# A change to a kernel

A Trainium2 kernel in raw Bass. Each change is traced through the code before it is run; then its result is given, and at the end why.

## The inputs

From the reference program:

~~~python
kernel_name = 'mk_hybrid_d2_jaxref_r8_4de81f'
~~~

The reference program's inputs, by name, type and shape:

~~~text
L0_attn_a_x: float32 [8, 256, 128]
L0_attn_a_W_r: float32 [128, 128]
L0_attn_a_b_r: float32 [128]
L0_attn_a_W_k: float32 [128, 128]
L0_attn_a_b_k: float32 [128]
L0_attn_a_W_v: float32 [128, 128]
L0_attn_a_b_v: float32 [128]
L0_attn_a_W_g: float32 [128, 128]
L0_attn_a_b_g: float32 [128]
L0_attn_a_W_o: float32 [128, 128]
L0_attn_a_b_o: float32 [128]
L0_attn_a_decay: float32 [16, 1, 1]
L0_attn_a_eta: float32 [16, 1, 1]
L0_attn_a_time_mix_r: float32 [1, 1, 128]
L0_attn_a_time_mix_k: float32 [1, 1, 128]
L0_attn_a_time_mix_v: float32 [1, 1, 128]
L0_attn_a_time_mix_g: float32 [1, 1, 128]
L0_attn_a_gn_weight: float32 [128]
L0_attn_a_gn_bias: float32 [128]
L0_attn_b_Wq: float32 [128, 512]
L0_attn_b_bq: float32 [512]
L0_attn_b_Wk: float32 [128, 128]
L0_attn_b_bk: float32 [128]
L0_attn_b_Wv: float32 [128, 512]
L0_attn_b_bv: float32 [512]
L0_attn_b_sink_scalars: float32 [64, 1, 1]
L0_attn_b_v_nulls: float32 [64, 8]
L0_attn_b_Wo: float32 [128, 128]
L0_attn_b_bo: float32 [128]
L0_ffn_Wqkv: float32 [6, 128, 3072]
L0_ffn_q_scale: float32 [6, 64]
L0_ffn_k_scale: float32 [6, 64]
L0_ffn_Wo: float32 [6, 1024, 128]
L0_ffn_ln_g: float32 [6, 128]
L0_ffn_ln_b: float32 [6, 128]
L0_ffn_W1: float32 [6, 128, 682]
L0_ffn_b1: float32 [6, 682]
L0_ffn_W2: float32 [6, 341, 128]
L0_ffn_b2: float32 [6, 128]
L1_attn_a_Wz: float32 [128, 128]
L1_attn_a_bz: float32 [128]
L1_attn_a_Wza: float32 [128, 128]
L1_attn_a_bza: float32 [128]
L1_attn_a_Wy: float32 [128, 128]
L1_attn_a_by: float32 [128]
L1_attn_a_Wya: float32 [128, 128]
L1_attn_a_bya: float32 [128]
L1_attn_a_norm_w: float32 [128]
L1_attn_a_lc_re: float32 [128]
L1_attn_a_lc_im: float32 [128]
L1_attn_b_wq: float32 [128, 128]
L1_attn_b_wk: float32 [128, 128]
L1_attn_b_wv: float32 [128, 128]
L1_attn_b_wo: float32 [128, 128]
L1_ffn_Wq: float32 [128, 128]
L1_ffn_Wk: float32 [128, 128]
L1_ffn_Wv: float32 [128, 128]
L1_ffn_Wo: float32 [128, 128]
L1_ffn_Wff: float32 [128, 128]
~~~

## The kernel

This version passes the check below. Parts that the changes do not touch are left out, as marked.

~~~python
from contextlib import ExitStack
import numpy as np
import concourse.bass as bass
from concourse import mybir
F32 = mybir.dt.float32
BF16 = mybir.dt.bfloat16
ALU = mybir.AluOpType
ACT = mybir.ActivationFunctionType
AX_X = mybir.AxisListType.X
ds = bass.ds
P = 128
B, T, C = 8, 256, 128
N = B * T
CH = 512
NCH = N // CH
DEPTH, FH, FD = 6, 16, 64
WIN = 32
INNER = FH * FD
PAIRS = FH // 2
DI = int(C * 4 * 2 / 3)
DIM = [min(P, DI - P * m) for m in range(-(-DI // P))]
UNITS_IN_BODY = 2
TILES = 2 * UNITS_IN_BODY
BODIES = B // UNITS_IN_BODY
NEG = -1.0e30
INPUTS = {}
def nth(turn, per_turn, j):
    return turn * per_turn + j + 1
def rotary_constants():
# ... lines 30 to 36 left out
    scale = base[None, :] ** power[:, None]
    scale = np.concatenate([scale, scale], -1)
# ... lines 39 to 49 left out
    first = m.copy()
# ... lines 51 to 83 left out
def program(nc, d, out, parts=ALL):
    ctx = ExitStack()
    with ctx:
# ... lines 87 to 95 left out
            def take(self, cols):
                got = arena[:, self.at:self.at + cols]
                self.at += cols
                assert self.at <= arena_cols, self.at
                return got
        XO = sb("XO", N)
        XN = sb("XN", N)
# ... lines 103 to 105 left out
        PS = ctx.enter_context(nc.psum_tensor("PS", [P, 8, CH], F32))
# ... lines 107 to 127 left out
        KT = [attn.take(PAIRS * (WIN + T)).rearrange("p (m t) -> p m t", m=PAIRS) for _ in range(UNITS_IN_BODY)]
        V = [attn.take(INNER) for _ in range(TILES)]
# ... lines 130 to 153 left out
        ln_scaled = sem("ln_scaled")
# ... lines 155 to 195 left out
        def wait_alone(eng, semaphore, count):
            if not isinstance(count, int):
                count = eng.compute_val(count)
            eng.wait_ge(phase_end, 0)
            eng.wait_ge(semaphore, count)
# ... lines 201 to 258 left out
        def ln_vector(dve, n, src, dst, gain=None):
# ... lines 260 to 262 left out
            def scale(c):
# ... lines 264 to 289 left out
        def fa_tensor(pe, call, n0):
# ... lines 291 to 326 left out
            def scores(g, tt, s):
                uu, par = divmod(tt, 2)
                if s == 0:
                    wait_alone(pe, turned_copied, nth(g, TURN_PER, place_qk(tt, 3)) + 2)
                    wait_alone(pe, mask_ready, nth(g, TILES, tt))
                for m in range(PAIRS):
                    for w in range(4):
                        at = par * P + w * WIN
                        last = pe.matmul(PS[w * WIN:(w + 1) * WIN, SCORE + s, m * FD:(m + 1) * FD],
                                         qT[s * FD:(s + 1) * FD, m, w * WIN:(w + 1) * WIN],
                                         KT[uu % 2][s * FD:(s + 1) * FD, m, at:at + 2 * WIN],
                                         start=False, stop=True, skip_group_check=True)
                last.then_inc(scores_ready, 1)
# ... lines 340 to 348 left out
            def heads(g, tt, half, final):
                par = tt % 2
                if half == 0:
                    pe.wait_ge(turned_copied, nth(g, TURN_PER, place_probs(tt, 1, final)) + 2)
                    pe.wait_ge(o_copied, nth(g, HEAD_PER, head_index(tt, 1)))
                    wait_alone(pe, vw_ready[par], nth(g, 2, tt // 2) * (16 * VW_COPIES[par]))
                for m in range(half * PAIRS // 2, (half + 1) * PAIRS // 2):
                    for w in range(4):
                        for s in range(2):
                            rows = slice(s * FD, (s + 1) * FD)
                            at = (m // 2) * P + w * WIN
                            last = pe.matmul(PS[(m % 2) * FD:(m % 2 + 1) * FD, HEAD + head_index(tt, s) % 2, at:at + WIN],
                                             VW[par][rows, w, m * FD:(m + 1) * FD], PT[rows, m, w * WIN:(w + 1) * WIN],
                                             start=True, stop=True)
                            if m == PAIRS - 1 and w == 3:
                                last.then_inc(o_ready, 1)
            def project(run, b, uu, half):
                g = run * BODIES + b
                n = 5 * uu + 4
                if half == 0:
                    if b == 0 and uu == 0:
                        pe.wait_ge(wo_loaded, (run + 1) * LOADS_WO)
                    pe.wait_ge(o_copied, nth(g, HEAD_PER, n))
                else:
                    pe.wait_ge(o_copied, nth(g, HEAD_PER, n - 1) + 2)
                for m in range(half * PAIRS // 2, (half + 1) * PAIRS // 2):
                    last = pe.matmul(PS[:, HEAD + n % 2, 0:T], Wo[:, m, :], AT[uu][:, m, :],
                                     start=(m == 0), stop=(m == PAIRS - 1))
                if half == 1:
                    last.then_inc(o_ready, 1)
# ... lines 379 to 630 left out
        def fa_scalar(act, call, n0):
# ... lines 632 to 662 left out
            def copy_turned(g, tt, c):
# ... lines 664 to 667 left out
                to = qT[:, m, :] if c < 2 else KT[uu % 2][:, m, WIN + par * P:WIN + (par + 1) * P]
                act.activation(to, PS[:, TURN + n % 2, :].rearrange("p (m t) -> p m t", m=4), ACT.Copy)\
                   .then_inc(turned_copied, 1)
            def exps(g, tt):
                act.wait_ge(scores_read, nth(g, TILES, tt) + 1)
                act.activation(E, sm, ACT.Exp).then_inc(exp_ready, 1)
            def write_mask(g, tt):
                S = PS[:, SCORE:SCORE + 2, :].rearrange("p s (m e) -> p (s m) e", e=FD)
# ... lines 676 to 691 left out
            def copy_projected(g, uu):
                n = 5 * uu + 4
                act.wait_ge(o_ready, nth(g, HEAD_PER, n))
                act.wait_ge(stream_added, nth(g, UNITS_IN_BODY, uu))
                act.activation(ysb, PS[:, HEAD + n % 2, 0:T], ACT.Copy).then_inc(o_copied, 1)
            M = len(DIM)
            def shift(g, b):
                at = (b - 1) % BODIES * CH
                act.wait_ge(stream_added, nth(g - 1, UNITS_IN_BODY, 1) + 1)
                act.activation(fx[0:64, :], XT[0:64, at:at + CH], ACT.Copy)
                act.activation(fx[64:128, :].rearrange("p (b t) -> p b t", t=T)[:, :, 1:T],
                               XT[64:128, at:at + CH].rearrange("p (b t) -> p b t", t=T)[:, :, 0:T - 1], ACT.Copy)\
                   .then_inc(shifted, 1)
# ... lines 705 to 712 left out
            def copy_gate(g, m, bank):
                act.wait_ge(up_ready, nth(g - 1, 2 * M, m))
                act.activation(gl[0:DIM[m], m, :], PS[0:DIM[m], QKV + bank, :], ACT.Identity,
                               bias=fvec[0:DIM[m], 3 + m:4 + m]).then_inc(gate_copied, 1)
# ... lines 717 to 800 left out
        def fa_vector(dve, call, n0):
            h3 = lambda a: a.rearrange("p (h e) -> p h e", e=FD)
            def softmax_shift(g, tt):
                S = PS[:, SCORE:SCORE + 2, :].rearrange("p s (m e) -> p (s m) e", e=FD)
# ... lines 805 to 809 left out
            def softmax_norm(g, tt, probs_turned):
# ... lines 811 to 816 left out
                rc = sst[:, 2, :].rearrange("p (s m o) -> p s m o", s=2, o=1).broadcast_to([P, 2, PAIRS, FD])
# ... lines 818 to 832 left out
            def add_stream(g, b, uu):
                at = slice((b * UNITS_IN_BODY + uu) * T, (b * UNITS_IN_BODY + uu + 1) * T)
# ... lines 835 to 848 left out
            def gated(g, m, bank):
                rows = slice(0, DIM[m])
# ... lines 851 to 854 left out
            def add_down(g, b, j, bank):
                at = (b - 1) % BODIES * CH + j * T
# ... lines 857 to 904 left out
        def fa_gpsimd(pool, call):
# ... lines 906 to 912 left out
            def rotate(g, tt, qk_turned):
                par = tt % 2
                for k in range(2):
                    part = slice(k * INNER, (k + 1) * INNER)
                    heads = lambda a: a[:, part].rearrange("p (h e) -> p h e", e=FD)
# ... lines 918 to 921 left out
                    halves = lambda a: a.rearrange("p h (s e) -> p h s e", s=2)
# ... lines 923 to 969 left out
        def ffn_sync(sp, call, K):
# ... lines 971 to 987 left out
            def windows(g, tt, first):
# ... lines 989 to 992 left out
                for w in range(4):
                    for half in range(2):
                        at = w + half - 1
                        if at < 0 and par == 0:
                            continue
                        fr = V[tt][at * WIN:(at + 1) * WIN, :] if at >= 0 else V[tt - 1][3 * WIN:4 * WIN, :]
                        for s in range(2):
                            rows = slice(s * FD + half * WIN, s * FD + (half + 1) * WIN)
# ... lines 1001 to 1210 left out
        def a0_scalar(act, n0):
# ... lines 1212 to 1218 left out
            for k in range(4):
                for c in range(NCH):
                    act.wait_ge(s_proj, k * NCH + c + 1)
                    bank = PS[:, (k % 2) * 4 + c, :]
                    to = chunk(a0_out[:, k * N:(k + 1) * N], c) if k < 3 else chunk(a0_G, c)
                    act.activation(to, bank, ACT.Sigmoid if k in (0, 3) else ACT.Identity,
                                   bias=a0_vec[:, 4 + k:5 + k]).then_inc(s_act, 1)
# ... lines 1226 to 1229 left out
            act.activation(a0_rn, a0_rn, ACT.Exp, bias=eps[:, 1:2], scale=-0.5).then_inc(s_rn, 1)
            act.wait_ge(s_unit, 5)
            with act.Fori(0, T // STEPS) as turn:
                for q in range(STEPS):
# ... lines 1234 to 1240 left out
                    act.activation(a0_small[:, 1:2], a0_small[:, 0:1], ACT.Ln, bias=eps[:, 3:4],
                                   scale=1.0 / MAX_NORM2).then_inc(scan_norm, 1)
# ... lines 1243 to 1245 left out
                    act.activation(a0_F[:, ds(g + 1, 1)], a0_small[:, 2:3], ACT.Exp, scale=-0.5).then_inc(scan_norm, 1)
            act.wait_ge(s_stat, 9)
            act.activation(a0_small[:, 42:43], a0_small[:, 41:42], ACT.Ln, bias=eps[:, 0:1]).then_inc(s_rn, 1)
            act.wait_ge(s_rn, 3)
            act.activation(a0_small[:, 43:44], a0_small[:, 42:43], ACT.Exp, scale=-0.5).then_inc(s_rn, 1)
        def a0_tensor(pe, n0):
            ln_tensor(pe, n0, XO)
            for k in range(4):
                pe.wait_ge(s_mix, k + 1)
                for c in range(NCH):
                    if k >= 2:
                        pe.wait_ge(s_act, (k - 2) * NCH + c + 1)
                    if k == 0 and c == 0:
                        pe.wait_ge(ln_scaled, (n0 + 1) * NCH)
# ... lines 1260 to 1298 left out
        def a1_tensor(pe, n0):
            ln_tensor(pe, n0, XO)
            pe.wait_ge(a1_loaded, 16 * 6)
            pe.wait_ge(ln_scaled, (n0 + 1) * NCH)
            for k in range(3):
                for c in range(NCH):
                    if k == 2:
                        pe.wait_ge(a1_gate, c + 1)
                    pe.matmul(PS[:, (k % 2) * 4 + c, :], a1_w[k], chunk(XN, c), start=True, stop=True)\
# ... lines 1308 to 1314 left out
        def a1_scalar(act, n0):
            ln_scalar(act, n0)
            for k, of in ((0, 0), (1, 2)):
                for c in range(NCH):
# ... lines 1319 to 1321 left out
                    act.activation(chunk(a1_S, c), PS[:, c, :], ACT.Sigmoid, bias=a1_vec[:, of:of + 1])\
                       .then_inc(a1_sigmoid, 1)
            log_exp_tables(act)
            for c in range(NCH):
# ... lines 1326 to 1329 left out
                act.activation(chunk(a1_S, c), PS[:, 4 + c, :], ACT.Ln, bias=eps[:, 2:3]).then_inc(a1_log, 1)
                act.wait_ge(a1_log, c + 1)
                act.activation(chunk(a1_S, c), chunk(a1_S, c), ACT.Exp, scale=-0.5).then_inc(a1_rms, 1)
        def a1_vector(dve, n0):
            ln_vector(dve, n0, XO, XN)
# ... lines 1335 to 1352 left out
            for k in range(2):
                table_of = lambda j: a1_tab[:, j:j + 1, :].broadcast_to([P, B, T])
# ... lines 1355 to 1362 left out
            cross = a1_cross.rearrange("p (o t) -> p o t", o=1).broadcast_to([P, CH // T, T])
# ... lines 1364 to 1379 left out
                dve.wait_ge(a1_y, c + 1)
                dve.tensor_tensor(chunk(XO, c), chunk(XO, c), chunk(a1_GY, c), ALU.add)
        SMALL = 16
        GROUPS, HEADS_IN_GROUP, GROUP = 4, 4, 32
        PAIRS8 = SMALL // 2
        hd = Space(0)
        hd_w = [hd.take(C) for _ in range(5)]
        hd_only = hd.take(HEADS_IN_GROUP)
        hd_x = hd.take(T)
        hd_q = hd.take(T)
        hd_k = hd.take(T)
        hd_m = [hd.take(T) for _ in range(HEADS_IN_GROUP)]
# ... lines 1392 to 1399 stand in the diff
        hd_y = hd.take(N)
        hd_loaded = sem("hd_loaded")
        hd_zeroed = sem("hd_zeroed")
        hd_entered = sem("hd_entered")
        hd_proj = sem("hd_proj")
        hd_projected = sem("hd_projected")
        hd_masked = sem("hd_masked")
        hd_scores = sem("hd_scores")
        hd_max = sem("hd_max")
        hd_bias = sem("hd_bias")
        hd_exp = sem("hd_exp")
        hd_recip = sem("hd_recip")
        hd_v_ready = sem("hd_v_ready")
        hd_out = sem("hd_out")
        hd_copied = sem("hd_copied")
        tail_lin = sem("tail_lin")
        tail_sq = sem("tail_sq")
        tail_sum = sem("tail_sum")
        tail_floor = sem("tail_floor")
        tail_log = sem("tail_log")
        tail_rn = sem("tail_rn")
        tail_z = sem("tail_z")
        tail_gelu = sem("tail_gelu")
        MIX_SCALE = float(1.0 / np.sqrt(np.float32(C)))
        def head_of(u, s):
            return 2 * (u % 2) + s, u // 2
        def mix_sync(sp):
# ... lines 1427 to 1478 stand in the diff
                    if k == 0 and c == 0:
                        pe.wait_ge(hd_copied, (run + 1) * B + 1)
                    if k == 1:
                        pe.wait_ge(tail_z, nth(n - 1, NCH, c))
                    pe.matmul(PS[:, c, :], hd_w[3 + k], chunk(hd_Z, c), start=True, stop=True).then_inc(tail_lin, 1)
# ... lines 1484 to 1528 stand in the diff
                    act.wait_ge(tail_lin, nth(n, NCH, c))
                    act.activation(chunk(hd_sq, c), PS[:, c, :], ACT.Square).then_inc(tail_sq, 1)
                for c in range(NCH):
                    act.wait_ge(tail_floor, nth(n, NCH, c))
                    act.activation(chunk(hd_rn, c), chunk(hd_rn, c), ACT.Ln, scale=float(C * 2 ** 24)).then_inc(tail_log, 1)
                    act.wait_ge(tail_log, nth(n, NCH, c))
                    act.activation(chunk(hd_rn, c), chunk(hd_rn, c), ACT.Exp, bias=eps[:, 1:2], scale=-0.5)\
                       .then_inc(tail_rn, 1)
# ... lines 1537 to 1586 stand in the diff
                    dve.wait_ge(tail_sum, nth(n, NCH, c))
                    dve.tensor_scalar(chunk(hd_rn, c), PS[:, 4 + c, :], 1e-24 / C, None, ALU.max).then_inc(tail_floor, 1)
                for c in range(NCH):
                    dve.wait_ge(tail_rn, nth(n, NCH, c))
                    dve.tensor_tensor(chunk(hd_Z, c), PS[:, c, :], chunk(hd_rn, c), ALU.mult).then_inc(tail_z, 1)
# ... lines 1592 to 1597 stand in the diff
        BLOCKS = 3 * P
        b1_s = [b1.take(2 * BLOCKS).rearrange("p (h j) -> p h j", h=2) for _ in range(2)]
        b1_e = [b1.take(2 * BLOCKS).rearrange("p (h j) -> p h j", h=2) for _ in range(2)]
        b1_t = [b1.take(2 * BLOCKS).rearrange("p (h j) -> p h j", h=2) for _ in range(2)]
        b1_added = sem("b1_added")
        b1_max = sem("b1_max")
        b1_sum = sem("b1_sum")
        b1_probs = sem("b1_probs")
        b1_turned = sem("b1_turned")
        b1_copied = sem("b1_copied")
        b1_lin = sem("b1_lin")
        B1_SCALE = float(1.0 / np.sqrt(8.0))
        ROW_BLOCKS = ((0, P), (P, BLOCKS))
        def b1_sync(sp):
            for k, name in enumerate(("wq", "wk", "wv", "wo")):
                sp.dma_start(hd_w[k], d[f"b1_{name}"]).then_inc(hd_loaded, 16)
            sp.dma_start(hd_only, d["c_only"]).then_inc(hd_loaded, 16)
            sp.dma_start(b1_mask, d["c_causal"]).then_inc(hd_loaded, 16)
        def b1_tensor(pe, run, n0):
            ln_tensor(pe, n0, XO)
            wait_alone(pe, hd_loaded, 16 * 6 * (run + 1))
            def project(g):
                pe.wait_ge(hd_entered, g + 1)
                for k in range(2):
                    last = pe.matmul(PS[:, 7, k * T:(k + 1) * T], hd_w[k], hd_x, start=True, stop=True)
                last.then_inc(hd_proj, 1)
            def batch(g, b, final):
                def scores(u):
                    if u >= 2:
                        wait_alone(pe, b1_added, nth(b, 2 * PAIRS8, 2 * (u - 2) + 1))
                    for q, lo, hi in ((0, 0, P), (P, P, BLOCKS)):
                        for s in range(2):
                            grp, v = head_of(u, s)
                            rows = slice(grp * GROUP, (grp + 1) * GROUP)
                            last = pe.matmul(PS[:, (u % 2) * 2 + s, lo:hi], hd_m[v][rows, q:q + P], b1_ks[rows, lo:hi],
                                             start=True, stop=True)
                    last.then_inc(hd_scores, 1)
                def turn(u):
# ... lines 1636 to 1638 left out
                    for s in range(2):
                        for k, at in enumerate((0, 2, 1)):
                            last = pe.transpose(PS[:, 4 + s, at * P:(at + 1) * P],
                                                b1_e[u % 2][:, s, k * P:(k + 1) * P], ident[:])
                    last.then_inc(b1_turned, 1)
                def heads(u):
                    pe.wait_ge(b1_copied, nth(b, PAIRS8, u))
                    if u == 0:
                        pe.wait_ge(hd_v_ready, (g + 1) * PAIRS8)
                    for t, q, lo, hi in ((0, 0, 0, T), (1, P, T, BLOCKS)):
                        for s in range(2):
                            grp, v = head_of(u, s)
                            rows = slice(grp * GROUP, (grp + 1) * GROUP)
                            at = grp * VGROUP + v * GROUP
                            last = pe.matmul(PS[rows, 6, q:T], hd_vm[:, t, at:at + GROUP], b1_t[u % 2][:, s, lo:hi],
                                             start=(v == 0 and t == 0), stop=(v == HEADS_IN_GROUP - 1 and t == 1),
                                             skip_group_check=True)
                    last.then_inc(hd_out, 1)
                wait_alone(pe, hd_masked, (g + 1) * HEADS_IN_GROUP)
                wait_alone(pe, hd_projected, g * 3 + 2)
                for t in range(2):
                    last = pe.matmul(PS[:, 7, t * C:(t + 1) * C], hd_x[:, t * P:(t + 1) * P], hd_w[2], start=True, stop=True)
                last.then_inc(hd_proj, 1)
                scores(0)
                scores(1)
                for u in range(PAIRS8):
                    if u + 2 < PAIRS8:
                        scores(u + 2)
                    turn(u)
                    if u > 0:
                        heads(u - 1)
                    if u == PAIRS8 - 3 and not final:
                        project(g + 1)
                heads(PAIRS8 - 1)
            project(run * B + 1)
            with pe.Fori(0, B - 1) as b:
                batch(run * B + b + 1, b, False)
            batch(run * B + B, B - 1, True)
            pe.wait_ge(hd_copied, (run + 1) * B + 1)
            for c in range(NCH):
                pe.matmul(PS[:, c, :], hd_w[3], chunk(hd_Z, c), start=True, stop=True).then_inc(b1_lin, 1)
        def b1_scalar(act, run, n0):
            ln_scalar(act, n0)
            wait_alone(act, ln_scaled, (n0 + 1) * NCH)
            def enter(g, b):
                act.wait_ge(hd_proj, g * 2)
                act.activation(hd_x, XN[:, ds(b * T, T)], ACT.Copy).then_inc(hd_entered, 1)
            def copy_projected(g):
                act.wait_ge(hd_proj, g * 2 + 1)
                act.wait_ge(hd_scores, g * PAIRS8)
                act.activation(b1_ks[:, 0:T], PS[:, 7, T:2 * T], ACT.Copy)
                act.activation(b1_ks[:, T:T + P], PS[:, 7, T:T + P], ACT.Copy).then_inc(hd_projected, 1)
                act.wait_ge(hd_masked, g * HEADS_IN_GROUP)
                act.activation(hd_q, PS[:, 7, 0:T], ACT.Copy).then_inc(hd_projected, 1)
            def batch(g, b, final):
                act.wait_ge(hd_proj, g * 2 + 2)
                act.wait_ge(hd_v_ready, g * PAIRS8)
                act.activation(hd_v, PS[:, 7, 0:2 * C].rearrange("p (t n) -> p t n", t=2), ACT.Copy)\
                   .then_inc(hd_projected, 1)
                if not final:
                    enter(g + 1, b + 1)
                def copy(u):
                    act.wait_ge(b1_turned, nth(b, PAIRS8, u))
                    if u >= 2:
                        act.wait_ge(hd_out, nth(g, PAIRS8, u - 2))
                    act.activation(b1_t[u % 2], PS[:, 4:6, 0:BLOCKS], ACT.Copy).then_inc(b1_copied, 1)
                for u in range(PAIRS8):
                    act.wait_ge(hd_bias, nth(g, PAIRS8, u))
                    if u >= 2:
                        act.wait_ge(b1_turned, nth(b, PAIRS8, u - 2))
                    for s in range(2):
                        for t, (lo, hi) in enumerate(ROW_BLOCKS):
                            st = hd_st[u % 2]
                            last = act.activation(b1_e[u % 2][:, s, lo:hi], b1_s[u % 2][:, s, lo:hi], ACT.Exp,
                                                  bias=st[:, 4 + 2 * t + s:5 + 2 * t + s], scale=B1_SCALE,
                                                  accum_out=st[:, 8 + 2 * t + s:9 + 2 * t + s])
                    last.then_inc(hd_exp, 1)
# ... lines 1716 to 1720 left out
                act.wait_ge(hd_out, (g + 1) * PAIRS8)
                act.activation(hd_Z[:, ds(b * T, T)], PS[:, 6, 0:T], ACT.Copy).then_inc(hd_copied, 1)
# ... lines 1723 to 1727 left out
        def b1_vector(dve, run, n0):
            ln_vector(dve, n0, XO, XN)
            dve.memset(hd_vm, 0.0).then_inc(hd_zeroed, 1)
            wait_alone(dve, hd_loaded, 16 * 6 * (run + 1))
            wait_alone(dve, hd_zeroed, run + 1)
            def mask(g):
                dve.wait_ge(hd_projected, g * 3 + 2)
                dve.wait_ge(hd_scores, g * PAIRS8)
                for v in range(HEADS_IN_GROUP):
                    dve.tensor_scalar(hd_m[v], hd_q, hd_only[:, v:v + 1], None, ALU.mult).then_inc(hd_masked, 1)
            def batch(g, b, final):
                dve.wait_ge(hd_projected, g * 3 + 3)
                dve.wait_ge(hd_out, g * PAIRS8)
                for t in range(2):
                    to = hd_vm[:, t, :].rearrange("p (h x) -> p h x", x=40)[:, :, 0:8]
                    last = dve.tensor_copy(to, hd_v[:, t, :].rearrange("p (h x) -> p h x", x=8))
                last.then_inc(hd_v_ready, PAIRS8)
                def shift(u):
                    st, S = hd_st[u % 2], b1_s[u % 2]
                    dve.wait_ge(hd_scores, nth(g, PAIRS8, u))
                    if u >= 2:
                        dve.wait_ge(hd_exp, nth(g, PAIRS8, u - 2))
                    banks = PS[:, (u % 2) * 2:(u % 2) * 2 + 2, :]
                    mask = b1_mask.rearrange("p (o j) -> p o j", o=1).broadcast_to([P, 2, 2 * P])
                    dve.tensor_copy(S[:, :, 2 * P:BLOCKS], banks[:, :, 2 * P:BLOCKS]).then_inc(b1_added, 1)
                    dve.tensor_tensor(S[:, :, 0:2 * P], banks[:, :, 0:2 * P], mask, ALU.add).then_inc(b1_added, 1)
                    dve.wait_ge(b1_added, nth(b, 2 * PAIRS8, 2 * u + 1))
                    for t, (lo, hi) in enumerate(ROW_BLOCKS):
                        dve.tensor_reduce(st[:, 2 * t:2 * t + 2], S[:, :, lo:hi], AX_X, ALU.max)\
                           .then_inc(hd_max if t else b1_max, 1)
                    dve.wait_ge(b1_max, nth(b, PAIRS8, u))
                    dve.wait_ge(hd_max, nth(g, PAIRS8, u))
                    dve.tensor_scalar(st[:, 4:8], st[:, 0:4], -B1_SCALE, None, ALU.mult).then_inc(hd_bias, 1)
                def normalise(u):
                    st, e = hd_st[u % 2], b1_e[u % 2]
# ... lines 1763 to 1786 left out
        BR, BH = 4, 16
        UNITS = BH
        PAIRS_B0 = UNITS // 2
        STAGES = UNITS // 4
# ... lines 1791 to 1868 left out
        def b0_tensor(pe, n0):
# ... lines 1870 to 1889 left out
            def scores(b, par, i):
                p, k = divmod(i, 3)
                n = p // 2
                rows_of = lambda s: slice((2 * (p % 2) + s) * 32, (2 * (p % 2) + s + 1) * 32)
                if i % CHUNKS == 0:
                    wait_alone(pe, b0_entered, nth(b, 2, 2 * (i // CHUNKS) + 1))
                if i % 6 == 0:
                    wait_alone(pe, b0_km, nth(b, STAGES, n))
                wait_alone(pe, b0_soft, nth(b, CHUNKS, i - 3) + 3)
                kt, qt = BLOCK_KEYS[k]
                for s in range(2):
                    last = pe.matmul(PS[:, 2 * k + s, :], b0_KM[n % 2][rows_of(s), kt * P:(kt + 1) * P],
                                     b0_qb[(par + i // CHUNKS) % 2][rows_of(s), :, qt * P:(qt + 1) * P],
                                     start=True, stop=True)
                last.then_inc(b0_scores, 1)
            def heads(b, par, p):
                pe.wait_ge(b0_evac, nth(b, PAIRS_B0, p - 1) + 1)
                for u in (2 * p, 2 * p + 1):
                    h0 = head_of_unit(u) * BR
                    half = (u % 2) * T
                    pe.wait_ge(b0_masked, nth(b, UNITS, u))
                    w = b0_w[:, u % 8, :].rearrange("p (k r j) -> p k r j", k=3, r=BR)
                    value = lambda kt, r: b0_vb[par][:, kt * VROW + (h0 + r) * 9:kt * VROW + (h0 + r) * 9 + 32]
                    for r in range(BR):
                        pe.matmul(PS[r * 32:(r + 1) * 32, 6, half:half + T], value(0, r), w[:, 0:3:2, r, :],
                                  start=True, stop=False, skip_group_check=True)
                    for r in range(BR):
                        last = pe.matmul(PS[r * 32:(r + 1) * 32, 6, half + P:half + T], value(1, r), w[:, 1, r, :],
                                         start=False, stop=True, skip_group_check=True)
                last.then_inc(b0_out, 1)
# ... lines 1920 to 1991 left out
        def b0_vector(dve, n0):
# ... lines 1993 to 2000 left out
            for c in range(NCH):
                for j in range(PAIRS_QK):
                    n = ITEMS * c + 2 * j
                    to = chunk(b0_Q[:, j, :], c) if j < BR else chunk(b0_K, c)
# ... lines 2005 to 2034 left out
            def masked_keys(b, n):
                at = (b + n // STAGES) * T
# ... lines 2037 to 2051 left out
            def context(b, p):
# ... lines 2053 to 2057 left out
                X = b0_ctx.rearrange("p (s q r e) -> p s q r e", s=2, q=2, e=8)
# ... lines 2059 to 2071 left out
                for q in range(2):
                    to = CT5[:, ds(b * 2 + q, 1), g2:g2 + 2, v, :].rearrange("p o s e -> p (o s) e")
# ... lines 2074 to 2127 left out
        K, n0, run, plan, calls = 1, 0, 0, [], {"ffn": 0, "mix": 0}
        for part in parts:
# ... lines 2130 to 2137 left out
        def _(sp):
# ... lines 2139 to 2155 left out
        def _(pe):
            load_tensor(pe)
            meet(pe, 1)
            for part, K, n0, call, run in plan:
# ... lines 2160 to 2168 left out
                if part == "mix":
# ... lines 2170 to 2175 left out
        def _(act):
            act.sem_inc(qkv_copied, 2)
            act.sem_inc(turned_copied, 2)
            act.sem_inc(o_copied, 2)
            act.sem_inc(b0_out, 4)
            act.sem_inc(scan_norm, 4)
            for semaphore, of_batch in ((hd_entered, 1), (hd_proj, 2), (hd_projected, 3), (hd_scores, PAIRS8),
                                        (hd_exp, PAIRS8), (hd_out, PAIRS8), (hd_copied, 1)):
                act.sem_inc(semaphore, of_batch)
            load_scalar(act)
            meet(act, 1)
            for part, K, n0, call, run in plan:
# ... lines 2188 to 2196 left out
                if part == "mix":
# ... lines 2198 to 2203 left out
        def _(dve):
            dve.sem_inc(scores_read, 1)
            dve.sem_inc(b0_soft, 3)
            dve.sem_inc(b0_evac, 1)
            dve.sem_inc(b0_turned, 2)
            dve.sem_inc(b0_done, 1)
            dve.sem_inc(t1_ready, 3)
            dve.sem_inc(t2_ready, 3)
            dve.sem_inc(norm2_own, 1)
            for semaphore, of_batch in ((hd_masked, HEADS_IN_GROUP), (hd_max, PAIRS8), (hd_bias, PAIRS8),
                                        (hd_recip, PAIRS8), (hd_v_ready, PAIRS8)):
                dve.sem_inc(semaphore, of_batch)
            dve.sem_inc(stream_added, 1)
            dve.sem_inc(down_added, 8)
            meet(dve, 1)
            for part, K, n0, call, run in plan:
# ... lines 2220 to 2227 left out
                    a1_vector(dve, n0)
                if part == "mix":
                    mix_vector(dve, run, call, n0)
                if part == "attn_b1":
                    b1_vector(dve, run, n0)
                meet(dve, K + 1)
        @block.gpsimd
        def _(pool):
            meet(pool, 1)
            for part, K, n0, call, run in plan:
                if part == "ffn":
                    ffn_gpsimd(pool, call, K, n0)
# ... lines 2240 to 2245 stand in the diff
    d = {k: a[k] for k in ("L0_attn_a_x", "L0_ffn_Wqkv", "L0_ffn_Wo", "L0_ffn_W1", "L0_ffn_W2")}
    b1 = a["L0_ffn_b1"]
    vectors = np.zeros((DEPTH, P, 9), np.float32)
    vectors[:, :, 0] = a["L0_ffn_ln_g"]
    vectors[:, :, 1] = a["L0_ffn_ln_b"]
    vectors[:, :, 2] = a["L0_ffn_b2"]
    for m, rows in enumerate(DIM):
        vectors[:, :rows, 3 + m] = b1[:, DI + P * m:DI + P * m + rows]
        vectors[:, :rows, 6 + m] = b1[:, P * m:P * m + rows]
    d["ffn_vectors"] = vectors
    q, k = a["L0_ffn_q_scale"], a["L0_ffn_k_scale"]
    d["ffn_scales"] = np.concatenate([q, k, np.roll(q, FD // 2, 1), np.roll(k, FD // 2, 1)], 1)
# ... lines 2258 to 2260 left out
    for k, name in enumerate("rkvg"):
        v[:, k] = a[f"L0_attn_a_time_mix_{name}"].reshape(C)
# ... lines 2263 to 2276 left out
    order = np.arange(C).reshape(16, 4, 2).transpose(0, 2, 1).reshape(-1)
    swapped = order.reshape(16, 2, 4)[:, ::-1].reshape(-1)
    Wq, bq = a["L0_attn_b_Wq"].reshape(C, 4, C), a["L0_attn_b_bq"].reshape(4, C)
    d["b0_Wq"] = np.stack([Wq[:, :, order], Wq[:, :, swapped]], 2).reshape(C, 8 * C)
# ... lines 2281 to 2283 left out
    v[:, 0:8] = np.stack([bq[:, order], bq[:, swapped]], 1).reshape(8, C).T
    v[:, 8], v[:, 9], v[:, 10] = bk[order], bk[swapped], a["L0_attn_b_bo"]
    d["b0_vectors"] = v
    by_head = lambda m: m.reshape(-1, 4, 16, 8).transpose(0, 2, 1, 3).reshape(-1, 4 * C)
# ... lines 2288 to 2292 left out
def kernel(**inputs):
# ... lines 2294 to 2299 left out
    out = nc.dram_tensor("out_x", (B, T, C), F32, kind="ExternalOutput").ap()
    program(nc, d, out)
    return run_bass_kernel_spmd(nc, [arrays], core_ids=[0]).results[0]["out_x"]
~~~

## The check

Each version is built for the chip and then run in the instruction-level simulator with its race detector on. The run must end, and the outputs must be finite and agree with the reference within bounds. A version can fail by a data race, a semaphore race, a deadlock, NaN or inf, wrong values, a read of memory that it has not written, or a refusal by the build. The simulator fills memory that was never written with NaN and refuses most reads of bytes that still belong to an earlier tile.

## Change 1, to the kernel above

~~~diff
--- before.py
+++ after.py
@@ -1392,8 +1392,13 @@
         hd_v = hd.take(2 * C).rearrange("p (t n) -> p t n", t=2)
         VGROUP = HEADS_IN_GROUP * 40
         hd_vm = hd.take(2 * GROUPS * VGROUP).rearrange("p (t n) -> p t n", t=2)
-        hd_e = [hd.take(4 * T).rearrange("p (h t q) -> p h t q", h=2, t=2) for _ in range(2)]
         hd_st = [hd.take(16) for _ in range(2)]
+        RING = 3
+        mx_e = [hd.take(GROUPS * T).rearrange("p (h q) -> p h q", h=GROUPS) for _ in range(RING)]
+        mx_st = [hd.take(16) for _ in range(RING)]
+        mx_q = [hd.take(T) for _ in range(2)]
+        mx_m = [[hd.take(T) for _ in range(HEADS_IN_GROUP)] for _ in range(2)]
+        mx_v = [hd.take(2 * C).rearrange("p (t n) -> p t n", t=2) for _ in range(2)]
         hd_Z = hd.take(N)
         hd_sq = hd.take(N)
         hd_rn = hd.take(N)
@@ -1427,52 +1432,71 @@
             for k, name in enumerate(("Wq", "Wk", "Wv", "Wo", "Wff")):
                 sp.dma_start(hd_w[k], d[f"L1_ffn_{name}"]).then_inc(hd_loaded, 16)
             sp.dma_start(hd_only, d["c_only"]).then_inc(hd_loaded, 16)
-        def project_tensor(pe, g):
-            pe.wait_ge(hd_entered, g + 1)
-            for k in range(2):
-                last = pe.matmul(PS[:, 5, k * T:(k + 1) * T], hd_w[k], hd_x, start=True, stop=True)
-            last.then_inc(hd_proj, 1)
-            for t in range(2):
-                last = pe.matmul(PS[:, 6, t * C:(t + 1) * C], hd_x[:, t * P:(t + 1) * P], hd_w[2], start=True, stop=True)
-            last.then_inc(hd_proj, 1)
+        UNITS_MIX = B * PAIRS8
+        MIX_OUT, MIX_PROJ = 6, 7
+        def score_slot(u):
+            halves = PS[:, 0:6, :].rearrange("p b (h q) -> p (b h) q", h=2)
+            return halves[:, u % RING:2 * 6:RING, :]
         def mix_tensor(pe, run, call, n0):
             ln_tensor(pe, n0, XO)
             wait_alone(pe, hd_loaded, 16 * 6 * (run + 1))
-            def batch(g, final):
-                def scores(u):
-                    if u >= 2:
-                        wait_alone(pe, hd_exp, nth(g, PAIRS8, u - 2))
-                    for t in range(2):
-                        for s in range(2):
-                            grp, v = head_of(u, s)
-                            rows = slice(grp * GROUP, (grp + 1) * GROUP)
-                            last = pe.matmul(PS[:, (u % 2) * 2 + s, t * T:(t + 1) * T],
-                                             hd_m[v][rows, t * P:(t + 1) * P], hd_q[rows, :], start=True, stop=True)
-                    last.then_inc(hd_scores, 1)
-                def heads(u):
-                    pe.wait_ge(hd_v_ready, nth(g, PAIRS8, u))
-                    for t in range(2):
-                        for s in range(2):
-                            grp, v = head_of(u, s)
-                            at = grp * VGROUP + v * GROUP
-                            last = pe.matmul(PS[grp * GROUP:(grp + 1) * GROUP, 4, 0:T], hd_vm[:, t, at:at + GROUP],
-                                             hd_e[u % 2][:, s, t, :], start=(v == 0 and t == 0),
-                                             stop=(v == HEADS_IN_GROUP - 1 and t == 1), skip_group_check=True)
-                    last.then_inc(hd_out, 1)
-                wait_alone(pe, hd_masked, (g + 1) * HEADS_IN_GROUP)
-                wait_alone(pe, hd_projected, (g + 1) * 3)
-                scores(0)
-                scores(1)
-                for u in range(PAIRS8):
-                    if u + 2 < PAIRS8:
-                        scores(u + 2)
-                    heads(u)
-                    if u == PAIRS8 - 3 and not final:
-                        project_tensor(pe, g + 1)
-            project_tensor(pe, run * B + 1)
-            with pe.Fori(0, B - 1) as b:
-                batch(run * B + b + 1, False)
-            batch(run * B + B, True)
+            first = (run * B + 1) * PAIRS8
+            def project(b):
+                g = run * B + 1 + b
+                pe.wait_ge(hd_projected, g * 3)
+                x = XN[:, b * T:(b + 1) * T]
+                for k in range(2):
+                    last = pe.matmul(PS[:, MIX_PROJ, k * T:(k + 1) * T], hd_w[k], x, start=True, stop=True)
+                last.then_inc(hd_proj, 1)
+            def project_values(b):
+                g = run * B + 1 + b
+                pe.wait_ge(hd_projected, g * 3 + 2)
+                for t in range(2):
+                    x = XN[:, b * T + t * P:b * T + (t + 1) * P]
+                    last = pe.matmul(PS[:, MIX_PROJ, t * C:(t + 1) * C], x, hd_w[2], start=True, stop=True)
+                last.then_inc(hd_proj, 1)
+            def scores(u):
+                b, n = divmod(u, PAIRS8)
+                v, t = divmod(n, 2)
+                g = run * B + 1 + b
+                if n == 0:
+                    pe.wait_ge(hd_masked, (g + 1) * HEADS_IN_GROUP)
+                    pe.wait_ge(hd_projected, g * 3 + 2)
+                if u >= RING:
+                    pe.wait_ge(hd_exp, first + u - RING + 1)
+                if u >= 1:
+                    wait_alone(pe, hd_scores, first + u)
+                for grp in range(GROUPS):
+                    rows = slice(grp * GROUP, (grp + 1) * GROUP)
+                    last = pe.matmul(score_slot(u)[:, grp, :], mx_m[b % 2][v][rows, t * P:(t + 1) * P], mx_q[b % 2][rows, :],
+                                     start=True, stop=True)
+                last.then_inc(hd_scores, 1)
+            def heads(u):
+                b, n = divmod(u, PAIRS8)
+                v, t = divmod(n, 2)
+                if n == 0:
+                    pe.wait_ge(hd_copied, run * B + 1 + b)
+                pe.wait_ge(hd_v_ready, first + u + 1)
+                for grp in range(GROUPS):
+                    at = grp * VGROUP + v * GROUP
+                    last = pe.matmul(PS[grp * GROUP:(grp + 1) * GROUP, MIX_OUT, 0:T], hd_vm[:, t, at:at + GROUP],
+                                     mx_e[u % RING][:, grp, :], start=(n == 0), stop=(n == PAIRS8 - 1),
+                                     skip_group_check=True)
+                last.then_inc(hd_out, 1)
+            pe.wait_ge(ln_scaled, (n0 + 1) * NCH)
+            project(0)
+            project_values(0)
+            scores(0)
+            scores(1)
+            for u in range(UNITS_MIX):
+                b, n = divmod(u, PAIRS8)
+                if n == 2 and b + 1 < B:
+                    project(b + 1)
+                if n == 4 and b + 1 < B:
+                    project_values(b + 1)
+                if u + 2 < UNITS_MIX:
+                    scores(u + 2)
+                heads(u)
             for k in range(2):
                 n = 2 * call + k
                 for c in range(NCH):
@@ -1484,45 +1508,47 @@
                 for c in range(NCH):
                     pe.wait_ge(tail_sq, nth(n, NCH, c))
                     pe.matmul(PS[:, 4 + c, :], mean_w[:], chunk(hd_sq, c), start=True, stop=True).then_inc(tail_sum, 1)
-        def project_scalar(act, g, b):
-            act.wait_ge(hd_proj, g * 2)
-            act.activation(hd_x, XN[:, ds(b * T, T)], ACT.Copy).then_inc(hd_entered, 1)
         def mix_scalar(act, run, call, n0):
             ln_scalar(act, n0)
-            wait_alone(act, ln_scaled, (n0 + 1) * NCH)
-            def copy_projected(g):
+            act.sem_inc(hd_entered, B)
+            first = (run * B + 1) * PAIRS8
+            def copy_keys(b):
+                g = run * B + 1 + b
                 act.wait_ge(hd_proj, g * 2 + 1)
-                act.wait_ge(hd_scores, g * PAIRS8)
-                act.activation(hd_q, PS[:, 5, 0:T], ACT.Copy).then_inc(hd_projected, 1)
                 act.wait_ge(hd_masked, g * HEADS_IN_GROUP)
-                act.activation(hd_k, PS[:, 5, T:2 * T], ACT.Copy).then_inc(hd_projected, 1)
+                act.activation(hd_k, PS[:, MIX_PROJ, T:2 * T], ACT.Copy).then_inc(hd_projected, 1)
+                act.wait_ge(hd_scores, (g - 1) * PAIRS8)
+                act.activation(mx_q[b % 2], PS[:, MIX_PROJ, 0:T], ACT.Identity, scale=MIX_SCALE).then_inc(hd_projected, 1)
+            def copy_values(b):
+                g = run * B + 1 + b
                 act.wait_ge(hd_proj, g * 2 + 2)
-                act.wait_ge(hd_v_ready, g * PAIRS8)
-                act.activation(hd_v, PS[:, 6, 0:2 * C].rearrange("p (t n) -> p t n", t=2), ACT.Copy)\
+                act.wait_ge(hd_v_ready, (g - 1) * PAIRS8)
+                act.activation(mx_v[b % 2], PS[:, MIX_PROJ, 0:2 * C].rearrange("p (t n) -> p t n", t=2), ACT.Copy)\
                    .then_inc(hd_projected, 1)
-            def batch(g, b, final):
-                if not final:
-                    project_scalar(act, g + 1, b + 1)
-                for u in range(PAIRS8):
-                    act.wait_ge(hd_bias, nth(g, PAIRS8, u))
-                    if u >= 2:
-                        act.wait_ge(hd_out, nth(g, PAIRS8, u - 2))
-                    for s in range(2):
-                        for t in range(2):
-                            st = hd_st[u % 2]
-                            last = act.activation(hd_e[u % 2][:, s, t, :], PS[:, (u % 2) * 2 + s, t * T:(t + 1) * T],
-                                                  ACT.Exp, bias=st[:, 4 + 2 * s + t:5 + 2 * s + t], scale=MIX_SCALE,
-                                                  accum_out=st[:, 8 + 2 * s + t:9 + 2 * s + t])
-                    last.then_inc(hd_exp, 1)
-                if not final:
-                    copy_projected(g + 1)
-                act.wait_ge(hd_out, (g + 1) * PAIRS8)
-                act.activation(hd_Z[:, ds(b * T, T)], PS[:, 4, 0:T], ACT.Copy).then_inc(hd_copied, 1)
-            project_scalar(act, run * B + 1, 0)
-            copy_projected(run * B + 1)
-            with act.Fori(0, B - 1) as b:
-                batch(run * B + b + 1, b, False)
-            batch(run * B + B, B - 1, True)
+            def copy_out(b):
+                act.wait_ge(hd_out, first + (b + 1) * PAIRS8)
+                act.activation(hd_Z[:, b * T:(b + 1) * T], PS[:, MIX_OUT, 0:T], ACT.Copy).then_inc(hd_copied, 1)
+            def exps(u):
+                st = mx_st[u % RING]
+                act.wait_ge(hd_bias, first + u + 1)
+                if u >= RING:
+                    act.wait_ge(hd_out, first + u - RING + 1)
+                for grp in range(GROUPS):
+                    last = act.activation(mx_e[u % RING][:, grp, :], score_slot(u)[:, grp, :], ACT.Exp,
+                                          bias=st[:, grp:grp + 1], scale=1.0, accum_out=st[:, 4 + grp:5 + grp])
+                last.then_inc(hd_exp, 1)
+            copy_keys(0)
+            copy_values(0)
+            for u in range(UNITS_MIX):
+                b, n = divmod(u, PAIRS8)
+                exps(u)
+                if n == 0 and b > 0:
+                    copy_out(b - 1)
+                if n == 3 and b + 1 < B:
+                    copy_keys(b + 1)
+                if n == 5 and b + 1 < B:
+                    copy_values(b + 1)
+            copy_out(B - 1)
             for k in range(2):
                 n = 2 * call + k
                 for c in range(NCH):
@@ -1537,50 +1563,35 @@
             for c in range(NCH):
                 act.wait_ge(tail_z, nth(2 * call + 1, NCH, c))
                 act.activation(chunk(hd_y, c), chunk(hd_Z, c), ACT.Gelu).then_inc(tail_gelu, 1)
-        def mask_vector(dve, g, source, which):
-            dve.wait_ge(hd_projected, g * 3 + which)
-            dve.wait_ge(hd_scores, g * PAIRS8)
-            for v in range(HEADS_IN_GROUP):
-                dve.tensor_scalar(hd_m[v], source, hd_only[:, v:v + 1], None, ALU.mult).then_inc(hd_masked, 1)
         def mix_vector(dve, run, call, n0):
             ln_vector(dve, n0, XO, XN)
             dve.memset(hd_vm, 0.0).then_inc(hd_zeroed, 1)
-            wait_alone(dve, hd_loaded, 16 * 6 * (run + 1))
+            dve.sem_inc(hd_max, UNITS_MIX)
             wait_alone(dve, hd_zeroed, run + 1)
-            def batch(g, final):
-                def shift(u):
-                    st = hd_st[u % 2]
-                    dve.wait_ge(hd_scores, nth(g, PAIRS8, u))
-                    dve.tensor_reduce(st[:, 0:4], PS[:, (u % 2) * 2:(u % 2) * 2 + 2, :]
-                                      .rearrange("p h (t q) -> p (h t) q", t=2), AX_X, ALU.max).then_inc(hd_max, 1)
-                    dve.wait_ge(hd_max, nth(g, PAIRS8, u))
-                    dve.tensor_scalar(st[:, 4:8], st[:, 0:4], -MIX_SCALE, None, ALU.mult).then_inc(hd_bias, 1)
-                def values(u):
-                    st = hd_st[u % 2]
-                    grp, v = head_of(u, 0)
-                    dve.wait_ge(hd_exp, nth(g, PAIRS8, u))
-                    dve.reciprocal(st[:, 12:16], st[:, 8:12]).then_inc(hd_recip, 1)
-                    dve.wait_ge(hd_recip, nth(g, PAIRS8, u))
-                    if u == 0:
-                        dve.wait_ge(hd_projected, (g + 1) * 3)
-                    dve.wait_ge(hd_out, g * PAIRS8)
-                    to = hd_vm[:, :, grp * VGROUP:(grp + 2) * VGROUP].rearrange("p t (h x) -> p t h x", h=2)\
-                        [:, :, :, v * 40:v * 40 + 8]
-                    fr = hd_v[:, :, grp * GROUP:(grp + 2) * GROUP].rearrange("p t (h x) -> p t h x", h=2)\
-                        [:, :, :, v * 8:v * 8 + 8]
-                    rc = st[:, 12:16].rearrange("p (h t o) -> p t h o", h=2, o=1).broadcast_to([P, 2, 2, 8])
-                    dve.tensor_tensor(to, fr, rc, ALU.mult).then_inc(hd_v_ready, 1)
-                shift(0)
-                for u in range(PAIRS8):
-                    if u + 1 < PAIRS8:
-                        shift(u + 1)
-                    values(u)
-                if not final:
-                    mask_vector(dve, g + 1, hd_k, 2)
-            mask_vector(dve, run * B + 1, hd_k, 2)
-            with dve.Fori(0, B - 1) as b:
-                batch(run * B + b + 1, False)
-            batch(run * B + B, True)
+            first = (run * B + 1) * PAIRS8
+            def shift(u):
+                dve.wait_ge(hd_scores, first + u + 1)
+                dve.tensor_reduce(mx_st[u % RING][:, 0:4], score_slot(u), AX_X, ALU.max, negate=True).then_inc(hd_bias, 1)
+            def values(u):
+                b, n = divmod(u, PAIRS8)
+                v, t = divmod(n, 2)
+                st = mx_st[u % RING]
+                dve.wait_ge(hd_exp, first + u + 1)
+                dve.reciprocal(st[:, 8:12], st[:, 4:8]).then_inc(hd_recip, 1)
+                if n == 0:
+                    dve.wait_ge(hd_projected, (run * B + 2 + b) * 3)
+                dve.wait_ge(hd_out, first + u - PAIRS8 + 1)
+                dve.wait_ge(hd_recip, first + u + 1)
+                to = hd_vm[:, t, :].rearrange("p (h x) -> p h x", x=VGROUP)[:, :, v * 40:v * 40 + 8]
+                fr = mx_v[b % 2][:, t, :].rearrange("p (h x) -> p h x", x=GROUP)[:, :, v * 8:v * 8 + 8]
+                rc = st[:, 8:12].rearrange("p (h o) -> p h o", o=1).broadcast_to([P, GROUPS, 8])
+                dve.tensor_tensor(to, fr, rc, ALU.mult).then_inc(hd_v_ready, 1)
+            shift(0)
+            shift(1)
+            for u in range(UNITS_MIX):
+                if u + 2 < UNITS_MIX:
+                    shift(u + 2)
+                values(u)
             for k in range(2):
                 n = 2 * call + k
                 for c in range(NCH):
@@ -1592,6 +1603,15 @@
             for c in range(NCH):
                 dve.wait_ge(tail_gelu, nth(call, NCH, c))
                 dve.tensor_tensor(chunk(XO, c), chunk(XO, c), chunk(hd_y, c), ALU.add)
+        def mix_gpsimd(pool, run):
+            wait_alone(pool, hd_loaded, 16 * 6 * (run + 1))
+            for b in range(B):
+                g = run * B + 1 + b
+                pool.wait_ge(hd_projected, g * 3 + 1)
+                pool.wait_ge(hd_scores, (g - 1) * PAIRS8)
+                for v in range(HEADS_IN_GROUP):
+                    only = hd_only[:, v:v + 1].broadcast_to([P, T])
+                    pool.tensor_tensor(mx_m[b % 2][v], hd_k, only, ALU.mult).then_inc(hd_masked, 1)
         b1 = Space(hd.at)
         b1_ks = b1.take(3 * P)
         b1_mask = b1.take(2 * P)
@@ -2240,6 +2260,8 @@
                     K += 1
                 if part == "attn_b0":
                     b0_gpsimd(pool)
+                if part == "mix":
+                    mix_gpsimd(pool, run)
                 meet(pool, K + 1)
 def laid_out(inputs):
     a = {k: np.asarray(v) for k, v in inputs.items()}
~~~

### Trace

**1. The hunks.**
- Hunk 1: `hd_e` goes; `mx_e` (3 × 1024 columns), `mx_st` (3 × 16), `mx_q` (2 × 256), `mx_m` (8 × 256) and `mx_v` (2 × 256) are taken from `hd`.
- Hunk 2: `mix_tensor` is unrolled over 64 units. Scores use banks 0–5 through `score_slot`, heads bank 6, projections bank 7, reading `XN` directly.
- Hunk 3: `mix_scalar` gains `copy_keys`, `copy_values`, `copy_out`, `exps` and `sem_inc(hd_entered, B)`.
- Hunk 4: `mix_vector` loses masking and its `hd_loaded` wait; `shift` uses `negate=True`; `sem_inc(hd_max, 64)` is added.
- Hunks 5–6: `mix_gpsimd` writes `mx_m` from `hd_k`.

**2. Space.** Added: 3072 + 48 + 512 + 2048 + 512 = 6192 columns; removed: 2048. `b1 = Space(hd.at)` moves up by 4144. `arena_cols` is left out, so `assert self.at <= arena_cols` cannot be evaluated.

**3. `score_slot` geometry.** `halves` has 12 entries; index i is bank i//2, half i%2.
- Slot 0: indices 0, 3, 6, 9 → banks 0, 1, 3, 4.
- Slot 1: indices 1, 4, 7, 10 → banks 0, 2, 3, 5.
- Slot 2: indices 2, 5, 8, 11 → banks 1, 2, 4, 5.

Within a slot the four row tiles (partitions 0, 32, 64, 96 of the operands) write four different banks. Across slots, each pair shares two banks: slots 0 and 1 share 0 and 3, slots 0 and 2 share 1 and 4, slots 1 and 2 share 2 and 5. Every score output spans all 128 partitions (`mx_m[...][rows, t*P:(t+1)*P]` has 128 columns), so it covers all four quadrants. The old code gave unit parity whole banks, `(u % 2) * 2 + s`, with no sharing.

**4. Row tiles across units.** `scores(1)` group 0 writes bank 0, as did `scores(0)` group 0; group 2 of slot 1 and group 2 of slot 0 both use bank 3. Slot 2 group 0 uses bank 1, which slot 0 group 1 wrote from another row tile. `wait_alone(pe, hd_scores, first + u)` holds each unit until the previous one has incremented, so TensorE against TensorE is ordered.

**5. TensorE write against VectorE read.** Take `first` = F. `scores(0)` raises `hd_scores` to F+1. `shift(0)` waits `hd_scores >= first + u + 1` = F+1, then `tensor_reduce` reads banks 0, 1, 3, 4. `scores(1)` waits, for u = 1, n = 1, only on `wait_alone(pe, hd_scores, first + u)` = F+1; the `hd_exp` wait needs `u >= RING`. Both are released by the same increment. `scores(1)` writes banks 0, 2, 3, 5. Does anything order the matmul into bank 0 columns 256–511 with the reduce of bank 0 columns 0–255? PE has no wait on `hd_bias` in `mix_tensor`, and `shift(0)` does not wait for F+2. Nothing orders them. The Trainium skill, page "PSUM — Partial Sum Buffer", states that two engines on one bank × quadrant at once collide even at disjoint columns, and that guarding must go by bank × quadrant, not by address. The bytes are disjoint, but banks 0 and 3 conflict.

**6. The same in steady state.** At u = 0 PE issues `project`-free `scores(2)` after `hd_scores >= F+2`, into banks 1, 2, 4, 5, while `exps(0)` (banks 0, 1, 3, 4, after `hd_bias >= F+1`) and `shift(1)` (banks 0, 2, 3, 5) may run. `exps(0)` on ScalarE and `shift(1)` on VectorE both read banks 0 and 3 with no wait between them; that page counts read against read as a collision too. Middle trip: `scores(30)` (slot 0) waits `hd_exp >= F+28`, which is `exps(27)`, while `exps(28)` reads slot 1, sharing banks 0 and 3. Last: `scores(63)` (slot 0) against `exps(61)` (slot 1), same banks. The conflict recurs on every trip.

**7. Byte-level reuse of a slot.** `scores(u)` waits for `exps(u-3)`, which followed `shift(u-3)` through `hd_bias`. `mx_e[u%3]` is rewritten after `hd_out >= first+u-2`, i.e. `heads(u-3)`. `mx_st[:, 0:4]` rewritten by `shift(u)` follows `scores(u)`, hence `exps(u-3)`. `st[:, 4:8]` rewritten by `exps(u)` follows `heads(u-3)`, which followed `values(u-3)`. These close.

**8. Bank 7.** With g = run·8+1+b, `project(b)` waits `hd_projected >= 3g`, the previous `copy_values`. `project_values` waits 3g+2, both key copies. `copy_values` waits `hd_proj >= 2g+2`. Preloads 3 and 2 match g = 1. Bank 7 has one user at a time. Bank 6: `heads` at n = 0 waits `hd_copied >= g`, which is `copy_out(b-1)`; four groups write four quadrants with `start=(n == 0)` each, independent zero regions.

**9. Deadlock.** `project(1)` at u = 2 needs 3·2 = 6 (run 0), given by `copy_values(0)`. `copy_keys(1)` after `exps(3)` needs `project(1)`, issued before `scores(4)`; `exps(3)` needs only `scores(3)` and `heads(0)`. `project_values(1)` at u = 4 needs `copy_keys(1)`, available. `copy_values(1)` after `exps(5)`: `exps(5)` needs `scores(5)` (u = 3) and `heads(2)`. `scores(8)` at u = 6 needs `hd_masked >= 12`, from the pool after `copy_keys(1)`. `copy_out(0)` after `exps(8)` needs `heads(7)`; `exps(8)` needs `heads(5)`; `heads(8)` follows. `values(0)` waits `hd_out >= F-7`, met by the preload. No cycle appears.

**10. GpSimd and SBUF buffers.** The pool operands `mx_m`, `hd_k`, `hd_only` are all SBUF. `hd_k` is rewritten after `hd_masked >= 4g`, the previous batch's masks. `mx_m[b%2]` and `mx_q[b%2]` were last read by batch b−2, finished at `hd_scores` = F + (b−1)·8 = g·8 − 8 = (g−1)·8, matching both waits. `mx_v` matches `(g-1)*PAIRS8` on `hd_v_ready` likewise. `hd_vm` slice (t, v) is written after `heads(u-8)`, but `heads` reads 32 columns from `grp*160 + v*32` while values sit at `v*40`: v = 1 reads 32–63 and holds 40–47; v = 0 reads 0–31; v = 2 reads 64–95 with 80–87; v = 3 reads 96–127 with 120–127. Each read meets only its own write.

**11. Counts.** `hd_entered` +8 and `hd_max` +64 reproduce the old per-run totals; `hd_bias`, `hd_recip`, `hd_exp`, `hd_out` each gain 64, as before. The sequencer increments on `hd_entered` and `hd_max` have no waiter in this part.

**12. Values.** `mx_q` now carries `MIX_SCALE`, the bias is −max with `scale=1.0`, equal to the old form. Whether `negate=True` is accepted is not shown by the printed lines; the Trainium skill does not say.

**13. Weighing.** The space assert and `negate` are unseen risks at build. Byte-level ordering, counts and values close. The fault the printed lines show is step 5: `scores(1)` and `shift(0)` touch banks 0 and 3 with no ordering, on every schedule, at the first unit. The forecast is a PSUM bank conflict reported as a data race.

Verdict before the run: it fails with a data race (chance of passing: 33 in 100).

### Result

The version failed with a data race.

~~~text
PsumBankConflict: PSUM bank conflict (core 0): PE WRITE(PS) and the earlier DVE READ(PS) both use PSUM bank 0, partitions 0-31, and nothing orders them: the earlier instruction is DVE instruction #4803 and engine PE is only synchronized with DVE instructions through #4801.
Prior Instruction I-31462 : DVE TensorReduce wait:S[hd_scores]>=9 out=[dt.float32@arena_set+7076:[[44400, 128], [1, 4]]] in=[dt.float32@PS_set:[[4096, 128], [768, 4], [1, 256]]] op=AluOpType.max axis=AxisListType.X negate=True  update:S[hd_bias]++1
Current Instruction I-18436 :  PE Matmult wait:S[hd_scores]>=9 out=[dt.float32@PS_set+256:[[4096, 128], [1, 256]]] in=[dt.float32@arena_set+7124:[[44400, 32], [1, 256]], dt.float32@arena_set+7764:[[44400, 32], [1, 128]]] start_tensor_calc=True stop_tensor_calc=True tile_size=(32, 128) tile_position=(0, 0) 
~~~

## Trying a fix

Step 5 found this: with F = 8, `scores(1)` and `shift(0)` both wait for `hd_scores` >= 9. PE writes at offset 256, bank 0; DVE reads bank 0 through step 768. PE is only synchronized with DVE instructions through #4801, so nothing orders its write with DVE #4803. Here slots are to have separate banks; these row tiles, where they share one, need a completion wait or an explicit drain.

~~~diff
--- before.py
+++ after.py
@@ -1437,5 +1437,5 @@
         def score_slot(u):
             halves = PS[:, 0:6, :].rearrange("p b (h q) -> p (b h) q", h=2)
-            return halves[:, u % RING:2 * 6:RING, :]
+            return halves[:, (u % RING) * GROUPS:(u % RING + 1) * GROUPS, :]
         def mix_tensor(pe, run, call, n0):
             ln_tensor(pe, n0, XO)
@@ -1467,5 +1467,8 @@
                 if u >= 1:
                     wait_alone(pe, hd_scores, first + u)
-                for grp in range(GROUPS):
+                for grp in (0, 2, 1, 3):
+                    if grp == 1:
+                        last.then_inc(hd_max, 1)
+                        wait_alone(pe, hd_max, first + u + 1)
                     rows = slice(grp * GROUP, (grp + 1) * GROUP)
                     last = pe.matmul(score_slot(u)[:, grp, :], mx_m[b % 2][v][rows, t * P:(t + 1) * P], mx_q[b % 2][rows, :],
@@ -1567,5 +1570,4 @@
             ln_vector(dve, n0, XO, XN)
             dve.memset(hd_vm, 0.0).then_inc(hd_zeroed, 1)
-            dve.sem_inc(hd_max, UNITS_MIX)
             wait_alone(dve, hd_zeroed, run + 1)
             first = (run * B + 1) * PAIRS8
~~~

Slots now hold banks 0-1, 2-3 and 4-5, so neighbouring units never share a bank, and reuse waits for `exps(u-3)`. Groups 0 and 2 finish before 1 and 3 write the same banks. PE raises `hd_max` once per unit, 64 per run, replacing the bulk increment of 64, so `first + u + 1` and the later counts in `b1_vector` hold. The risk is a race on `hd_max` between parts, or a fault hidden so far; passing is likely. Chance of passing: 85 in 100.

The patched version passed the check.

The run confirms that whole banks per slot, the wait between row tiles and the reuse of `hd_max` hold together; the patched version was not run on a chip. The patch cures the fault. It gives up the overlap of groups 0 and 2 with 1 and 3 inside a unit. The `wait_alone` on `hd_scores` in `scores` could likely go, since neighbouring units now use separate banks.

## Why change 1 failed

The deciding rule is in the Trainium skill, page "PSUM — Partial Sum Buffer": two engines must not access one bank × quadrant at once, even at disjoint columns. Before the change, each unit parity had two whole banks, `(u % 2) * 2 + s`, and inside a batch the `hd_exp` wait ordered their reuse. By the same page a chip would raise `PSUM_COLLISION` and the reduce could read wrong data whenever the accesses overlap.

The trace in hindsight. The forecast was right. Step 5 decided it, on the bank table of step 3, and both hold.

Step 2 rested on the left-out `arena_cols`, and step 12 left `negate=True` open. The result settles both: the kernel built and ran, and I-31462 carries `negate=True`.

The further conflicts of step 6, such as `exps(0)` against `shift(1)` on banks 0 and 3, were not reported in this run. The patched version does not have them, because its slots share no bank.

To carry over. When a change packs the slots of a PSUM ring into parts of banks, list the banks each slot touches and check that slots in flight together on different engines share no bank × quadrant. Waits that order the reuse of the same bytes do not order neighbours within a bank.
